# A change to a kernel

A Trainium2 kernel in Tile for eight cores. Each change is traced through the code before it is run; then its result is given, and at the end why.

## The inputs

From the reference program:

~~~python
kernel_name = 'mk_seq_preln_d1_jaxref_r8_34f60e'
_drawn_inputs = setup_float32
def setup_float32(seed: int=0):
    np.random.seed(seed)
    _w = jnp.asarray
    def _L0_attn_setup():
        import jax, jax.numpy as jnp
        import numpy as np
        EPS = 1e-05
        NUM_HEADS = 16
        FEATURE_DIM = 16
        CHUNK = 64
        def _phi(x):
            f = x.shape[-1]
            return (x[..., :, None] * x[..., None, :]).reshape(*x.shape[:-1], f * f)
        key = jax.random.key(0)
        ks = jax.random.split(key, 5)
        b, l, d = (4, 256, 128)
        h, f = (NUM_HEADS, FEATURE_DIM)
        hd = d // h
        scale = 0.02
        return {'hidden_states': jax.random.normal(ks[0], (b, l, d), jnp.float32), 'Wq': jax.random.normal(ks[1], (d, h * f), jnp.float32) * scale, 'Wk': jax.random.normal(ks[2], (d, h * f), jnp.float32) * scale, 'Wv': jax.random.normal(ks[3], (d, h * hd), jnp.float32) * scale, 'Wo': jax.random.normal(ks[4], (h * hd, d), jnp.float32) * scale}
    _L0_attn_in = _L0_attn_setup()
    def _L0_ffn_setup():
        import jax, jax.numpy as jnp
        import numpy as np
        B, S, D, E, K = (4, 256, 128, 8, 2)
        H = 4 * D
        key = jax.random.key(0)
        ks = jax.random.split(key, 4)
        sc = lambda n: 1.0 / np.sqrt(n)
        return {'x': jax.random.normal(ks[0], (B, S, D), jnp.float32), 'gate_w': jax.random.normal(ks[1], (D, E), jnp.float32) * sc(D), 'gate_b': jnp.zeros((E,), jnp.float32), 'w1': jax.random.normal(ks[2], (E, D, H), jnp.float32) * sc(D), 'b1': jnp.zeros((E, H), jnp.float32), 'w2': jax.random.normal(ks[3], (E, H, D), jnp.float32) * sc(H), 'b2': jnp.zeros((E, D), jnp.float32)}
    _L0_ffn_in = _L0_ffn_setup()
    _d = {'L0_attn_hidden_states': _L0_attn_in['hidden_states'], 'L0_attn_Wq': _L0_attn_in['Wq'], 'L0_attn_Wk': _L0_attn_in['Wk'], 'L0_attn_Wv': _L0_attn_in['Wv'], 'L0_attn_Wo': _L0_attn_in['Wo'], 'L0_ffn_gate_w': _L0_ffn_in['gate_w'], 'L0_ffn_gate_b': _L0_ffn_in['gate_b'], 'L0_ffn_w1': _L0_ffn_in['w1'], 'L0_ffn_b1': _L0_ffn_in['b1'], 'L0_ffn_w2': _L0_ffn_in['w2'], 'L0_ffn_b2': _L0_ffn_in['b2']}
    _x0 = _d['L0_attn_hidden_states']
    _d['L0_attn_hidden_states'] = jax.random.normal(jax.random.fold_in(jax.random.key(0), 1), (16, 256, 128), dtype=_x0.dtype)
    del _x0
    return _d
def setup_float32(seed=0):
    import zlib
    import numpy as np
    out = dict(_drawn_inputs(seed))
    spreads = {'L0_ffn_gate_b': (0.0, 0.1), 'L0_ffn_b1': (0.0, 0.1), 'L0_ffn_b2': (0.0, 0.1)}
    factors = {}
    for name, (base, spread) in spreads.items():
        noise = np.random.default_rng([zlib.crc32(name.encode()), seed]).standard_normal(out[name].shape)
        drawn = base * np.exp(spread * noise) if base else spread * noise
        out[name] = jnp.asarray(drawn.astype(out[name].dtype))
    for name, factor in factors.items():
        out[name] = (out[name] * factor).astype(out[name].dtype)
    return out
def setup_inputs():
    return {k: jnp.asarray(v).astype(jnp.bfloat16) for k, v in setup_float32(0).items()}
~~~

## The kernel

This version passes the check below.

~~~python
import concourse.bass as bass
import concourse.tile as tile
from concourse import mybir
from concourse.replica_groups import PhysicalAddress, get_dma_mask_from_physical, logical_to_physical_core_id
BF = mybir.dt.bfloat16
F32 = mybir.dt.float32
U16 = mybir.dt.uint16
F16 = mybir.dt.float16
I32 = mybir.dt.int32
ALU = mybir.AluOpType
ACTF = mybir.ActivationFunctionType
AX = mybir.AxisListType
LN_TINY = -87.3365
NS = 258
def input_shard_spec():
    return {"L0_attn_hidden_states": (("core_a", "core_b", "hbm"), None, None)}
def kernel(tc, ins, outs):
    nc = tc.nc
    x = ins["L0_attn_hidden_states"]
    Wq, Wk, Wv, Wo = (ins["L0_attn_" + n] for n in ("Wq", "Wk", "Wv", "Wo"))
    gw, gb = ins["L0_ffn_gate_w"], ins["L0_ffn_gate_b"]
    w1, b1, w2, b2 = (ins["L0_ffn_" + n] for n in ("w1", "b1", "w2", "b2"))
    out = outs[0]
    with (
        tc.sbuf_pool(name="const", bufs=1) as cp,
        tc.sbuf_pool(name="work", bufs=2) as wp,
        tc.psum_pool(name="pg0", bufs=2) as pg0,
        tc.psum_pool(name="pg1", bufs=2) as pg1,
        tc.psum_pool(name="ps", bufs=4) as ps,
    ):
        pgs = (pg0, pg1)
        nc.scalar.preload_act_table_set("natural_log_exp_and_others")
        x_sb = [cp.tile([128, 2, 128], BF, name=f"x{b}") for b in range(2)]
        wq_sb = cp.tile([128, 256], BF, name="wq")
        wk_sb = cp.tile([128, 256], BF, name="wk")
        wv_sb = cp.tile([128, 128], BF, name="wv")
        wo_sb = cp.tile([128, 136], BF, name="wo")
        gw_sb = cp.tile([128, 8], BF, name="gw")
        gb_sb = cp.tile([128, 8], BF, name="gb")
        last = cp.tile([8, 512], BF, name="last")
        nlast = cp.tile([8, 512], BF, name="nlast")
        nrow = tc.dram_tile([8, 512], BF, name="nrow")
        b2_sb = cp.tile([128, 128], BF, name="b2")
        w1_sb = cp.tile([128, 8, 512], BF, name="w1")
        w2_sb = cp.tile([128, 8, 4, 128], BF, name="w2")
        nc.sync.dma_start(out=x_sb[0][:], in_=x[0].rearrange("(p j) d -> p j d", j=2))
        nc.scalar.dma_start(out=wk_sb[:], in_=Wk[:, :])
        nc.sync.dma_start(out=x_sb[1][:], in_=x[1].rearrange("(p j) d -> p j d", j=2))
        nc.scalar.dma_start(out=wq_sb[:], in_=Wq[:, :])
        nc.scalar.dma_start(out=last[:], in_=w1[:, 127, :])
        nc.sync.dma_start(out=wv_sb[:], in_=Wv[:, :])
        nc.sync.dma_start(out=gw_sb[:], in_=gw[:, :])
        nc.sync.dma_start(out=wo_sb[:, 0:128], in_=Wo[:, :])
        nc.sync.dma_start(out=gb_sb[:], in_=gb[:].unsqueeze(0).to_broadcast([128, 8]))
        row = cp.tile([128, 1], I32, name="row")
        nc.gpsimd.iota(row[:], pattern=[[0, 1]], base=0, channel_multiplier=1)
        par_t = cp.tile([128, 2], F32, name="par")
        ident = cp.tile([128, 128], BF, name="ident")
        nc.gpsimd.memset(ident[:], 0.0)
        nc.gpsimd.affine_select(
            out=ident[:], in_=ident[:], compare_op=ALU.not_equal, fill=1.0, base=0, pattern=[[-1, 128]], channel_multiplier=1
        )
        eps_t = cp.tile([128, 1], F32, name="eps")
        nc.gpsimd.memset(eps_t[:], 1e-5)
        vbd = cp.tile([128, 2, 4, 8, 18], BF, name="vbd")
        nc.gpsimd.memset(vbd[:], 0.0)
        nc.gpsimd.memset(vbd[0:64, :, :, :, 16], 1.0)
        nc.gpsimd.memset(vbd[64:128, :, :, :, 17], 1.0)
        A1 = [cp.tile([128, 8, 512], BF, name=f"A1_{b}") for b in range(2)]
        A2 = [cp.tile([128, 8, 256], BF, name=f"A2_{b}") for b in range(2)]
        mask = cp.tile([128, 64], BF, name="mask")
        nc.gpsimd.memset(mask[:], 1.0)
        for hh in range(2):
            sl = mask[64 * hh : 64 * hh + 64, :]
            nc.gpsimd.affine_select(
                out=sl, in_=sl, compare_op=ALU.is_ge, fill=0.0, base=0, pattern=[[1, 64]], channel_multiplier=-1
            )
        for b in range(2):
            nc.gpsimd.memset(A1[b][:, :, 0:64], 0.0)
            nc.gpsimd.memset(A2[b][:, :, 0:64], 0.0)
        ones = cp.tile([128, 128], BF, name="ones")
        nones = cp.tile([128, 128], BF, name="nones")
        ntri = cp.tile([128, 128], BF, name="ntri")
        iota = cp.tile([128, 8], F32, name="iota")
        iotas = cp.tile([128, NS], F16, name="iotas")
        oh = cp.tile([128, 2, 2, 128], BF, name="oh")
        gc = cp.tile([128, 8], F32, name="gc")
        idg = cp.tile([128, 136], BF, name="idg")
        gch = idg[:, 128:136]
        gcl = cp.tile([128, 8], BF, name="gcl")
        gbf = cp.tile([128, 8], F32, name="gbf")
        woT = cp.tile([128, 128], BF, name="woT")
        no_sync = mybir.DependencyInfo(mybir.DependencyClass.NoSync, mybir.DependencyReason.SCHED_ONLY)
        class InOrder:
            def __init__(self, engine):
                self.engine, self.last = engine, None
            def note(self, ret):
                ins = ret.ins
                if self.last is not None:
                    tc.add_manual_dep(ins, self.last, no_sync, reason="program order")
                self.last = ins.name
            def __getattr__(self, name):
                fn = getattr(self.engine, name)
                def call(*args, **kw):
                    ret = fn(*args, **kw)
                    self.note(ret)
                    return ret
                return call
        V, A, G, T_ = InOrder(nc.vector), InOrder(nc.scalar), InOrder(nc.gpsimd), InOrder(nc.tensor)
        e127 = cp.tile([128, 1], F32, name="e127")
        V.tensor_scalar(out=e127[:], in0=row[:], scalar1=127, scalar2=None, op0=ALU.is_equal)
        V.tensor_scalar(out=row[:], in0=row[:], scalar1=16, scalar2=None, op0=ALU.bitwise_and)
        for a in range(2):
            V.tensor_scalar(
                out=par_t[:, a : a + 1], in0=row[:], scalar1=16 * a, scalar2=0.25, op0=ALU.is_equal, op1=ALU.mult
            )
        engines = {"V": V, "A": A, "G": G, "P": T_}
        hop = {("V", "V"): 0.125, ("A", "A"): 0.15, ("G", "G"): 0.06, ("P", "P"): 0.16}
        done = {}
        def weave(tasks):
            free = dict.fromkeys(engines, 0.0)
            tiling = "P"
            live = [[pen, g, next(g)] for pen, g in tasks]
            while live:
                best = None
                for t in live:
                    choices, deps = t[2]
                    deps = [d if isinstance(d[0], float) else done.get(d) for d in deps]
                    if any(d is None for d in deps):
                        continue
                    plans = []
                    for eng, dur, extra in choices:
                        mode = eng
                        if eng in "PS":
                            eng, dur = "P", dur + 0.1 * (mode != tiling)
                        start = max([free[eng]] + [d[0] + hop.get((d[1], eng), 0.18) for d in deps])
                        plans.append((start + dur + extra, start, eng, dur, mode))
                    _, start, eng, dur, mode = min(plans)
                    if best is None or start + t[0] < best[0]:
                        best = (start + t[0], start, eng, dur, mode, t)
                assert best is not None, [t[2] for t in live]
                _, start, eng, dur, mode, t = best
                tiling = mode if mode in "PS" else tiling
                if eng == "P":
                    fill(start - free[eng])
                free[eng] = start + dur
                try:
                    t[2] = t[1].send((start + dur, eng))
                except StopIteration:
                    live.remove(t)
        def on(eng, dur, *deps):
            return ((eng, dur, 0.0),), deps
        def either(n, *deps, extra=0.0):
            return (("A", a_us(n), 0.0), ("V", v_us(n), extra)), deps
        def either16(n, *deps):
            return (("A", a_us(n), 0.0), ("V", v_us(n, 0.52), 0.0)), deps
        def evac(tok, out, in_):
            (A.copy if tok[1] == "A" else V.tensor_copy)(out=out, in_=in_)
        def v_us(n, rate=1.04):
            return 0.065 + n * rate * 1e-3
        def a_us(n):
            return 0.055 + n * 0.833e-3
        FILL = (1.0, 0.8)
        W_NS = (0.53e-3, 0.57e-3)
        def loads():
            nc.gpsimd.memset(b2_sb[:], 0.0)
            for q in range(2):
                es = slice(4 * q, 4 * q + 4)
                nc.sync.dma_start(out=w1_sb[:, es, :], in_=w1[es].rearrange("e d h -> d e h"))
                if q == 0:
                    nc.sync.dma_start(out=b2_sb[0:8, :], in_=b2[:, :])
            nc.gpsimd.tensor_copy(out=idg[:, 0:128], in_=ident[:])
            nc.gpsimd.memset(ones[:], 1.0)
            nc.gpsimd.memset(nones[:], -1.0)
            nc.gpsimd.affine_select(
                out=ntri[:], in_=nones[:], compare_op=ALU.is_ge, fill=0.0, base=0, pattern=[[-1, 128]], channel_multiplier=1
            )
            nc.gpsimd.iota(iota[:], pattern=[[1, 8]], base=0, channel_multiplier=0, allow_small_or_imprecise_dtypes=True)
            nc.gpsimd.iota(iotas[:], pattern=[[1, NS]], base=-1, channel_multiplier=0, allow_small_or_imprecise_dtypes=True)
            nc.gpsimd.memset(oh[:], 0.0)
            for b in range(2):
                nc.gpsimd.memset(xs_t[b][:, :, 127:128], 0.0)
        xs_t = [cp.tile([128, 2, 128], BF, name=f"xs{b}") for b in range(2)]
        loads()
        def shift_w1():
            yield on("A", 0.49, (1.5, "D"))
            A.mul(out=nlast[:], in_=last[:], mul=-1.0)
            sp = InOrder(nc.sync)
            sp.dma_start(out=nrow[:, :], in_=nlast[:])
            for q in range(2):
                es = slice(4 * q, 4 * q + 4)
                sp.dma_start(out=w2_sb[:, es], in_=w2[es].rearrange("e (p h) d -> p e h d", h=4))
            yield on("G", 0.13, (5.0, "D"))
            G.tensor_copy(out=gbf[:], in_=gb_sb[:])
            for q in range(2):
                yield on("G", 0.55, (7.0 + 0.6 * q, "D"))
                es = slice(4 * q, 4 * q + 4)
                G.dma_start(out=w1_sb[:, es, :], in_=nrow[es, :].unsqueeze(0).to_broadcast([128, 4, 512]), accum_op=ALU.add)
            nc.sync.dma_start(out=w1_sb[127:128], in_=b1[:, :].unsqueeze(0))
        def gate_consts():
            t = yield on("P", 0.05, ("v", 1))
            tg = pg1.tile([128, 8], F32, name="g1")
            T_.matmul(tg[:], lhsT=ones[:], rhs=gw_sb[:], start=True, stop=True)
            t1 = yield on("V", 0.08, t)
            V.scalar_tensor_tensor(
                out=gc[:], in0=tg[:], scalar=-1.0 / 128, in1=gw_sb[:], op0=ALU.mult, op1=ALU.add
            )
            t = yield on("P", 0.11)
            tw = pg1.tile([128, 128], BF, name="g1")
            T_.transpose(tw[:], wo_sb[:, 0:128], ident[:])
            t1 = yield on("V", 0.08, t1)
            V.tensor_copy(out=gch, in_=gc[:])
            t2 = yield on("V", 0.13, t)
            V.tensor_copy(out=woT[:], in_=tw[:])
            t = yield on("V", 0.08, t1)
            V.tensor_tensor(out=gcl[:], in0=gc[:], in1=gch, op=ALU.subtract)
            t = yield on("P", 0.05, t2, t1)
            tg2 = pg1.tile([128, 8], F32, name="g1")
            T_.matmul(tg2[:], lhsT=woT[:], rhs=gch, start=True, stop=True)
            t = yield on("V", 0.08, t)
            V.tensor_copy(out=wo_sb[:, 128:136], in_=tg2[:])
            done[("gate",)] = t
        S = [{}, {}]
        every = [cp.tile([128, 7, 256], BF, name=f"every{b}") for b in range(2)]
        def stats(src, name, ready):
            st = wp.tile([128, 2, 6], F32, name=name + "st")
            mv = wp.tile([128, 2, 2], F32, name=name + "mv")
            ts = []
            for j in range(2):
                ts.append((yield on("V", 0.2, ready)))
                V.bn_stats(out=st[:, j, :], in_=src[:, j, :])
            for j in range(2):
                ts[j] = yield on("V", 0.075, *([ts[j]]))
                V.bn_aggr(out=mv[:, j, :], in_=st[:, j, :])
            lg = wp.tile([128, 2], F32, name=name + "lg")
            rs = wp.tile([128, 2], F32, name=name + "rs")
            t = yield on("A", 0.19, *(ts))
            A.activation(out=lg[:], in_=mv[:, :, 1], func=ACTF.Ln, bias=eps_t[:], scale=1.0)
            t = yield on("A", 0.095, t)
            A.activation(out=rs[:], in_=lg[:], func=ACTF.Exp, bias=0.0, scale=-0.5)
            return mv, rs, t
        def stage_qkv(b):
            st = S[b]
            mv, rs, t = yield from stats(x_sb[b], "l1", (-0.18 if b == 0 else 0.54, "D"))
            xn = wp.tile([128, 2, 128], BF, name="xn")
            tx = []
            for j in range(2):
                tx.append((yield on("V", 0.225, t)))
                V.tensor_scalar(
                    out=xn[:, j, :], in0=x_sb[b][:, j, :], scalar1=mv[:, j, 0:1], scalar2=rs[:, j : j + 1],
                    op0=ALU.subtract, op1=ALU.mult,
                )
            tp = pgs[b].tile([128, 4, 128], BF, name=f"g{b}")
            for j in range(2):
                t = yield on("P", 0.11, *([tx[j]]))
                T_.transpose(tp[:, j, :], xn[:, j, :], ident[:])
            t2 = yield on("P", 0.22)
            for j in range(2):
                T_.transpose(tp[:, 2 + j, :], x_sb[b][:, j, :], ident[:])
            t = yield on("V", 0.33, t2)
            xnT = wp.tile([128, 256], BF, name="xnT")
            V.tensor_copy(out=xnT[:].rearrange("d (p j) -> d j p", j=2), in_=tp[:, 0:2, :])
            qT = st["qT"] = wp.tile([128, 2, 256], BF, name="qT")
            kbd = st["kbd"] = wp.tile([128, 2, 4, 2, 64], BF, name="kbd")
            pks, tk = [], []
            tr = None
            for T in range(2):
                tk.append((yield on("P", 0.43, *([t] if tr is None else [t, tr]))))
                pk = pgs[b].tile([128, 2, 256], F32, name=f"g{b}")
                pks.append(pk)
                cs = slice(128 * T, 128 * T + 128)
                T_.matmul(pk[:, 0, :], lhsT=wk_sb[:, cs], rhs=xnT[:], start=True, stop=True)
                T_.matmul(pk[:, 1, :], lhsT=wq_sb[:, cs], rhs=xnT[:], start=True, stop=True)
                if T == 0:
                    tr = yield on("V", 0.2, t2)
                    xrT = st["xrT"] = wp.tile([128, 2, 128], BF, name="xrT")
                    V.tensor_copy(out=xrT[:], in_=tp[:, 2:4, :])
            pkv = [pk[:, 0, :].rearrange("p (i t) -> p i t", t=64) for pk in pks]
            yield on("V", 0.6, *([tk[0]]))
            V.tensor_tensor(
                out=kbd[:, 0], in0=pkv[0].unsqueeze(2).to_broadcast([128, 4, 2, 64]),
                in1=par_t[:].unsqueeze(1).unsqueeze(3).to_broadcast([128, 4, 2, 64]), op=ALU.mult,
            )
            for par in range(2):
                yield on("A", 0.36, *([tk[1]]))
                A.activation(out=kbd[:, 1, :, par, :], in_=pkv[1], func=ACTF.Copy, scale=par_t[:, par : par + 1])
            t0 = yield on("V", 0.33, *([tk[0]]))
            V.tensor_copy(out=qT[:, 0, :], in_=pks[0][:, 1, :])
            done["kq", b, 0] = t0
            t1 = yield on("A", 0.27, *([tk[1]]))
            A.copy(out=qT[:, 1, :], in_=pks[1][:, 1, :])
            done["kq", b, 1] = t1
            tv = yield on("P", 0.45, t0)
            pv = pgs[b].tile([128, 4, 8, 2, 8], F32, name=f"g{b}")
            for i in range(4):
                for hh in range(2):
                    T_.matmul(
                        pv[64 * hh : 64 * hh + 64, i], lhsT=xnT[:, 64 * i : 64 * i + 64], rhs=wv_sb[:], start=True, stop=True,
                    )
            done["pv", b] = tv
            st["pv"] = pv
        def stage_v(b):
            yield on("V", 0.33, ("pv", b))
            pv = S[b]["pv"]
            V.tensor_copy(out=vbd[0:64, b, :, :, 0:8], in_=pv[0:64, :, :, 0, :])
            t = yield on("V", 0.33, ("pv", b))
            V.tensor_copy(out=vbd[64:128, b, :, :, 8:16], in_=pv[64:128, :, :, 1, :])
            done["v", b] = t
        def score(b, T, s, i, dst):
            r = slice(32 * s, 32 * s + 32)
            T_.matmul(
                dst, lhsT=S[b]["kbd"][r, T, i].rearrange("r par t -> r (par t)"), rhs=S[b]["qT"][r, T, 64 * i : 256],
                start=True, stop=True, tile_position=(32 * s, 0),
            )
        def domask(ap, eng):
            n = ap.shape[1:]
            eng.tensor_tensor(
                out=ap, in0=ap, in1=mask[:].unsqueeze(1).unsqueeze(1).to_broadcast([128, n[0], n[1], 64]), op=ALU.mult
            )
        MASK_US = {"V": 0.2, "G": 0.64}
        def slot(k):
            return [("alloc", k // 2 * 2 - 1)] * (k > 1) + [("evac", n) for n in (k - 5, k - 4) if n >= 0]
        def square(b, k, dst, view, n):
            how = SQ[k]
            t = yield on("A", a_us(n), ("sc", k)) if how == "A" else on("V", v_us(n), ("sc", k))
            done["evac", k] = t
            src = view(S[b]["sc", k])
            if how == "A":
                A.activation(out=dst, in_=src, func=ACTF.Square)
            else:
                V.tensor_copy(out=dst, in_=src)
                if how == "V":
                    t = yield on("V", v_us(n, 0.52), t)
                else:
                    t = yield on("G", 0.1 + n * 2.3e-3, t)
                engines[how].tensor_tensor(out=dst, in0=dst, in1=dst, op=ALU.mult)
            return t
        def scores_wide(b, k, T, u):
            t = yield on("S", 0.33, ("kq", b, T), *slot(k + 1))
            banks = [ps.tile([128, 512], F32, name="sc") for _ in range(2)]
            for i, c0, c1 in ((0, 192, 448), (1, 0, 192)):
                for n in range(2):
                    score(b, T, 2 * u + n, i, banks[n][:, c0:c1])
            for n in range(2):
                done["alloc", k + n] = done["sc", k + n] = t
                S[b]["sc", k + n] = banks[n]
        def wide(b, k, T, s):
            t = yield from square(b, k, A1[b][:, 4 * T + s, 64:512], lambda sc: sc[:, 0:448], 448)
            done["s1", b, T, s] = t
        def wide_mask(b, T, u, m):
            t = yield on(m, MASK_US[m], ("s1", b, T, 2 * u), ("s1", b, T, 2 * u + 1))
            pr = slice(4 * T + 2 * u, 4 * T + 2 * u + 2)
            domask(A1[b][:, pr, 64:448].rearrange("p s (k c) -> p s k c", c=192)[:, :, :, 0:64], engines[m])
            done["A1", b, T, u] = t
        def scores_narrow(b, k, u):
            t = yield on("S", 0.3, ("kq", b, 0), ("kq", b, 1), *slot(k + 1))
            banks = [ps.tile([128, 512], F32, name="sc") for _ in range(2)]
            for T in range(2):
                for i, c0, c1 in ((2, 64, 192), (3, 0, 64)):
                    for n in range(2):
                        score(b, T, 2 * u + n, i, banks[n][:, 192 * T + c0 : 192 * T + c1])
            for n in range(2):
                done["alloc", k + n] = done["sc", k + n] = t
                S[b]["sc", k + n] = banks[n]
        def narrow(b, k, s, m):
            dst = A2[b][:].rearrange("p (T s) c -> p s T c", s=4)[:, s, :, 64:256]
            t = yield from square(b, k, dst, lambda sc: sc[:, 0:384].rearrange("p (T c) -> p T c", c=192), 384)
            t = yield on(m, MASK_US[m], t)
            domask(dst[:, :, 0:128].rearrange("p T (k c) -> p T k c", c=64), engines[m])
            done["A2", b, s] = t
        def stage_post(b):
            st = S[b]
            pav = None
            for p8 in range(8):
                deps = [("v", b), ("A1", b, p8 // 4, p8 % 4 // 2), ("A2", b, p8 % 4)] + [("gate",)] * b
                t = yield on("P", 0.17, *deps)
                first = pav is None
                if first:
                    pav = pgs[b].tile([128, 2, 8, 18], F32, name=f"g{b}")
                a1, a2 = A1[b][:, p8, :], A2[b][:, p8, :]
                for tt, lhs, i in (
                    (0, a1[:, 256:384], 0), (0, a1[:, 0:128], 1), (1, a1[:, 384:512], 0), (1, a1[:, 128:256], 1),
                    (1, a2[:, 128:256], 2), (1, a2[:, 0:128], 3),
                ):
                    T_.matmul(
                        pav[:, tt, p8, :], lhsT=lhs, rhs=vbd[:, b, i, p8, :], start=first, stop=True, skip_group_check=True
                    )
                    first = False
            done["av", b] = t
            den = wp.tile([128, 2, 16], F32, name="den")
            t = yield on("V", 0.1, t)
            V.tensor_scalar(
                out=den[:].rearrange("p t (a c) -> p t a c", c=2), in0=pav[:, :, :, 16:18], scalar1=1e-5, scalar2=None, op0=ALU.add
            )
            rec = wp.tile([128, 2, 16], F32, name="rec")
            t = yield on("V", 0.27, t)
            V.reciprocal(out=rec[:], in_=den[:])
            o = wp.tile([128, 2, 16, 8], BF, name="o")
            to = []
            for tt in range(2):
                to.append((yield on("V", 0.2, t)))
                V.tensor_tensor(
                    out=o[:, tt].rearrange("p (a c) e -> p a c e", c=2),
                    in0=pav[:, tt, :, 0:16].rearrange("p a (c e) -> p a c e", c=2),
                    in1=rec[:, tt, :].rearrange("p (a c) -> p a c", c=2).unsqueeze(3).to_broadcast([128, 8, 2, 8]),
                    op=ALU.mult,
                )
            po = pgs[b].tile([128, 2, 128], BF, name=f"g{b}")
            for tt in range(2):
                t = yield on("P", 0.11, *([to[tt]]))
                T_.transpose(po[:, tt, :], o[:, tt].rearrange("p a e -> p (a e)"), ident[:])
            oT = wp.tile([128, 256], BF, name="oT")
            t = yield either16(256, t)
            evac(t, oT[:].rearrange("d (t p) -> d t p", t=2), po[:])
            t = yield on("P", 0.5, t, ("gate",))
            oTv = st["oTv"] = oT[:].rearrange("d (p j) -> d p j", j=2)
            pw = pgs[b].tile([128, 2, 136], F32, name=f"g{b}")
            xrT = st["xrT"]
            for j in range(2):
                T_.matmul(pw[:, j, :], lhsT=oTv[:, :, j], rhs=wo_sb[:], start=True, stop=False, skip_group_check=True)
                T_.matmul(pw[:, j, :], lhsT=xrT[:, j, :], rhs=idg[:], start=False, stop=True, skip_group_check=True)
                T_.matmul(pw[:, j, 128:136], lhsT=xrT[:, j, :], rhs=gcl[:], start=False, stop=True, skip_group_check=True)
            tw = t
            mv2, rs2, trs = yield from stats(pw[:, :, 0:128], "l2", t)
            done["pw", b] = t
            st["pw"] = pw
            lg = wp.tile([128, 2, 8], F32, name="lgt")
            m8 = wp.tile([128, 2, 8], F32, name="m8")
            i8 = wp.tile([128, 2, 8], U16, name="i8")
            ts, tm = [], []
            for j in range(2):
                ts.append((yield on("V", 0.14, trs)))
                V.scalar_tensor_tensor(
                    out=lg[:, j, :], in0=pw[:, j, 128:136], scalar=rs2[:, j : j + 1], in1=gbf[:], op0=ALU.mult, op1=ALU.add
                )
            for j in range(2):
                tm.append((yield on("V", 0.08, *([ts[j]]))))
                V.max(m8[:, j, :], lg[:, j, :])
            done["lgt", b] = ts[1]
            st["mean"] = mv2
            dd = wp.tile([128, 2, 8], F32, name="dd")
            ex = wp.tile([128, 2, 8], F32, name="ex")
            sm = wp.tile([128, 2], F32, name="sm")
            td = yield on("V", 0.085, *tm)
            V.tensor_tensor(out=dd[:], in0=m8[:], in1=m8[:, :, 0:1].to_broadcast([128, 2, 8]), op=ALU.subtract)
            for j in range(2):
                ti = yield on("V", 0.08, tm[j])
                V.max_index(i8[:, j, :], m8[:, j, :], lg[:, j, :])
            te = yield on("A", 0.105, td)
            A.activation(out=ex[:], in_=dd[:], func=ACTF.Exp)
            idx = wp.tile([128, 2], F32, name="idx")
            ti = yield on("V", 0.07, ti, td)
            V.scalar_tensor_tensor(
                out=idx[:], in0=dd[:, :, 1], scalar=LN_TINY, in1=i8[:, :, 1], op0=ALU.is_gt, op1=ALU.mult
            )
            ti = yield on("V", 0.07, ti)
            V.tensor_tensor(out=idx[:], in0=idx[:], in1=i8[:, :, 0], op=ALU.max)
            idb = idx[:].unsqueeze(2).to_broadcast([128, 2, 8])
            iob = iota[:].unsqueeze(1).to_broadcast([128, 2, 8])
            le = wp.tile([128, 2, 8], BF, name="le")
            tl = yield on("V", 0.085, ti)
            V.tensor_tensor(out=le[:], in0=iob, in1=idb, op=ALU.is_ge)
            ohb = oh[:, b, :, 0:8]
            to = yield on("V", 0.085, ti)
            V.tensor_tensor(out=ohb, in0=iob, in1=idb, op=ALU.is_equal)
            tp = yield on("P", 0.26, tl, to)
            pp = pgs[b].tile([128, 3, 8], F32, name=f"g{b}")
            for k, (mats) in enumerate((((ntri, 0), (nones, 1)), ((ntri, 1),), ())):
                T_.matmul(pp[:, k, :], lhsT=ones[:], rhs=le[:, 0, :], start=(k == 0), stop=False, skip_group_check=True)
                T_.matmul(pp[:, k, :], lhsT=ones[:], rhs=le[:, 1, :], start=False, stop=True, skip_group_check=True)
                for m, j in mats:
                    T_.matmul(pp[:, k, :], lhsT=m[:], rhs=ohb[:, j, :], start=False, stop=True, skip_group_check=True)
            tsm = yield on("V", 0.085, te)
            V.tensor_reduce(out=sm[:], in_=ex[:], op=ALU.add, axis=AX.X)
            tsm = yield on("V", 0.08, tsm)
            V.reciprocal(out=sm[:], in_=sm[:])
            c = wp.tile([128, 2], F32, name="c")
            tc_ = yield on("V", 0.07, ti)
            V.tensor_tensor(out=c[:], in0=idx[:], in1=i8[:, :, 0], op=ALU.is_gt)
            tsm = yield on("V", 0.07, tsm)
            V.scalar_tensor_tensor(out=sm[:], in0=sm[:], scalar=-1.0, in1=rs2[:], op0=ALU.mult, op1=ALU.mult)
            tc_ = yield on("V", 0.07, tc_, te)
            V.scalar_tensor_tensor(out=c[:], in0=ex[:, :, 1], scalar=-1.0, in1=c[:], op0=ALU.add, op1=ALU.mult)
            wsc = wp.tile([128, 2], F32, name="wsc")
            tc_ = yield on("V", 0.07, tc_, tsm)
            V.scalar_tensor_tensor(out=wsc[:], in0=c[:], scalar=1.0, in1=sm[:], op0=ALU.add, op1=ALU.mult)
            tmp = wp.tile([128, 2, 8], F32, name="tmp")
            pos = wp.tile([128, 2], F32, name="pos")
            cnt = st["cnt"] = wp.tile([1, 8], I32, name="cnt")
            st["pos"] = pos
            Pw = wp.tile([128, 2, NS], BF, name="Pw")
            tP = []
            for j in range(2):
                tP.append((yield on("V", 0.08, tp)))
                V.scalar_tensor_tensor(
                    out=tmp[:, j, :], in0=pp[:, j, :], scalar=1.0, in1=ohb[:, j, :], op0=ALU.mult, op1=ALU.mult,
                    accum_out=pos[:, j : j + 1],
                )
            for j in range(2):
                tP[j] = yield on("V", 0.26, tP[j], tc_)
                V.tensor_scalar(
                    out=Pw[:, j, :], in0=iotas[:], scalar1=pos[:, j : j + 1], scalar2=wsc[:, j : j + 1],
                    op0=ALU.is_equal, op1=ALU.mult,
                )
            yield on("A", 0.05, tp)
            A.activation(out=cnt[:, 0:6], in_=pp[0:1, 2, 0:6], func=ACTF.Copy, bias=1.0, scale=1.0)
            tcnt = yield on("A", 0.05, tp)
            A.activation(out=cnt[:, 6:8], in_=pp[0:1, 2, 5:7], func=ACTF.Copy, bias=float(NS - 1), scale=-1.0)
            done["pos", b] = tP[1]
            xs = xs_t[b]
            px = pgs[b].tile([128, NS], F32, name=f"g{b}")
            for j in range(2):
                t = yield on("P", 0.12, tP[j], ("xs", b, j))
                T_.matmul(px[:], lhsT=xs[:, j, :], rhs=Pw[:, j, :], start=(j == 0), stop=(j == 1))
            xsT = st["xsT"] = wp.tile([128, NS], BF, name="xsT")
            t = yield (("A", 0.36, 0.0), ("V", 0.38, 0.0)), (t,)
            if t[1] == "A":
                A.activation(out=xsT[:], in_=px[:], func=ACTF.Identity, bias=e127[:], scale=1.0)
            else:
                V.tensor_scalar(out=xsT[:], in0=px[:], scalar1=e127[:], scalar2=None, op0=ALU.add)
            done["xsT", b] = t
            done["cnt", b] = tcnt
        def stage_ffn(b):
            st = S[b]
            yield on("P", 0.3, ("cnt", b))
            xsT, cnt = st["xsT"], st["cnt"]
            lds, vals = nc.values_load_multi_w_load_instructions(
                cnt[0:1, 0:8], engines=[mybir.EngineType.PE], min_val=1, max_val=NS - 1,
                skip_runtime_bounds_check_because="token counts plus one",
            )
            for ld in lds:
                T_.note(ld)
            srs = [nc.tensor.shape_register(8 * b + e) for e in range(8)]
            T_.move_shape(srs[0:4], [[(1, v)] for v in vals[0:4]])
            T_.move_shape(srs[4:8], [[(step, v)] for step, v in zip((1, 1, -1, -1), vals[4:8])])
            def cols(ap, e):
                return (ap[:, 0:NS] if e < 6 else ap[:, NS - 1 :: -1]).shape_from_register(srs[e])
            order = (5, 4, 3, 2, 1, 0, 6, 7)
            expect = dict(zip(order, (137, 91, 55, 27, 9, 1, 119, 64)))
            def w_us(es, n):
                return sum(n * max(0.026, expect[e] * W_NS[b]) for e in es)
            hT = wp.tile([128, 4, NS], BF, name="hT")
            w1v = w1_sb[:].rearrange("d e (p h) -> d e p h", h=4)
            st["hT"] = hT
            for h in range(4):
                n = 4 * b + h
                deps = [("alloc", 24) if n == 0 else ("w1", (n - 1) // 4, (n - 1) % 4)]
                deps.append(("evac", 21 + n) if n < 3 else ("hT", (n - 3) // 4, (n - 3) % 4))
                t = yield on("P", w_us(order, 1), ("xsT", b), *deps)
                if n in (3, 6):
                    waste.append(ps.tile([128, 512], F32, name="sc"))
                ph = ps.tile([128, 512], F32, name="sc")
                for e in order:
                    T_.matmul(
                        cols(ph[:, 0:NS], e), lhsT=w1v[:, e, :, h], rhs=cols(xsT[:], e),
                        start=True, stop=True, skip_group_check=True,
                    )
                done["w1", b, h] = t
                st["ph", h] = ph
            done["ffn", b] = t
            th = [("hT", b, h) for h in range(4)]
            py = []
            ty = []
            for q in range(2):
                for n, e in enumerate(order):
                    t = yield on("P", w_us((e,), 2), th[2 * q], th[2 * q + 1], *([("PT", b)] if q == 0 else []))
                    if n == 0:
                        py.append(pgs[b].tile([128, NS], F32, name=f"g{b}"))
                    for h in (2 * q, 2 * q + 1):
                        T_.matmul(
                            cols(py[q][:], e), lhsT=w2_sb[:, e, h, :], rhs=cols(hT[:, h, :], e),
                            start=(h == 2 * q), stop=True, skip_group_check=True,
                        )
                ty.append(t)
                if q == 0:
                    done["w2", b] = t
                    st["py"] = py[0]
            PT = st["PT"]
            yT = wp.tile([128, 256], BF, name="yT")
            t = yield on("V", 0.335, t, ("y0", b))
            V.tensor_tensor(out=yT[:], in0=py[1][:, 1:257], in1=st["y0"][:], op=ALU.add)
            pz = pgs[b].tile([128, 2, 128], BF, name=f"g{b}")
            ty = t
            t = yield on("P", 0.13, t)
            for cc in range(2):
                T_.transpose(pz[:, cc, :], yT[:, 128 * cc : 128 * cc + 128], ident[:])
            y = wp.tile([128, 2, 128], BF, name="y")
            t = yield either16(256, t)
            evac(t, y[:], pz[:])
            yield on("P", 0.39, ty)
            po = pgs[b].tile([128, 2, 128], F32, name=f"g{b}")
            for j in range(2):
                T_.matmul(
                    po[:, j, :], lhsT=st["oTv"][:, :, j], rhs=wo_sb[:, 0:128],
                    start=(j == 0), stop=False, skip_group_check=True,
                )
                T_.matmul(
                    po[:, j, :], lhsT=st["xrT"][:, j, :], rhs=idg[:, 0:128], start=False, stop=False, skip_group_check=True
                )
                T_.matmul(
                    po[:, j, :], lhsT=PT[:, 2, j, :], rhs=b2_sb[:], start=False, stop=False, skip_group_check=True
                )
            t = yield on("P", 0.25, t)
            for j in range(2):
                for cc in range(2):
                    T_.matmul(
                        po[:, j, :], lhsT=PT[:, cc, j, :], rhs=y[:, cc, :],
                        start=False, stop=(cc == 1), skip_group_check=True,
                    )
            mine = st["mine"] = cp.tile([128, 256], BF, name=f"mine{b}")
            t = yield either(256, t)
            evac(t, mine[:].rearrange("p (j d) -> p j d", j=2), po[:])
            done["mine", b] = t
        def stage_relu(b, h):
            st = S[b]
            t = yield either(NS, ("w1", b, h))
            out, in_ = st["hT"][:, h, :], st["ph", h][:, 0:NS]
            if t[1] == "A":
                A.activation(out=out, in_=in_, func=ACTF.Relu)
            else:
                V.tensor_scalar(out=out, in0=in_, scalar1=0.0, scalar2=None, op0=ALU.max)
            done["hT", b, h] = t
        waste = []
        def fill(gap):
            if not waste or ("w1", 1, 3) in done:
                return
            cold = ("pw", 1) not in done
            for i in range(int(gap * FILL[0] / 0.213 + 0.5) if cold else int(gap * FILL[1] / 0.11 + 0.5)):
                T_.matmul(waste[-1][:, 0:256], lhsT=ident[:], rhs=w2_sb[:, i % 8, 0:2, :], start=True, stop=True)
        def warm_up():
            t = yield on("P", 0.05, *slot(24))
            waste.append(ps.tile([128, 512], F32, name="sc"))
            done["alloc", 24] = t
            T_.matmul(waste[-1][:, 0:256], lhsT=ident[:], rhs=w2_sb[:, 0, 0:2, :], start=True, stop=True)
        def stage_y0(b):
            y0 = S[b]["y0"] = wp.tile([128, 256], F32, name="y0")
            t = yield either(256, ("w2", b))
            evac(t, y0[:], S[b]["py"][:, 1:257])
            done["y0", b] = t
        def stage_xs(b):
            eng = None
            for j in range(2):
                both = ("A", 0.25, 0.0), ("V", 0.32, 0.0)
                t = yield [c for c in both if eng in (None, c[0])], (("lgt", b),)
                eng = t[1]
                pw, mean, out = S[b]["pw"], S[b]["mean"][:, j, 0:1], xs_t[b][:, j, 0:127]
                if eng == "A":
                    A.activation(out=out, in_=pw[:, j, 0:127], func=ACTF.Identity, bias=mean, scale=-1.0)
                else:
                    V.tensor_scalar(
                        out=out, in0=pw[:, j, 0:127], scalar1=mean, scalar2=-1.0, op0=ALU.subtract, op1=ALU.mult
                    )
                done["xs", b, j] = t
        def stage_p(b):
            P = S[b]["P"] = wp.tile([128, 2, NS], BF, name="P")
            for j in range(2):
                t = yield (("V", 0.2, 0.0), ("G", 0.7, 0.0)), (("pos", b),)
                engines[t[1]].tensor_scalar(
                    out=P[:, j, :], in0=iotas[:], scalar1=S[b]["pos"][:, j : j + 1], scalar2=None, op0=ALU.is_equal
                )
            done["P", b] = t
        def stage_pt(b):
            st = S[b]
            t = yield on("P", 0.36, ("xsT", b), ("P", b))
            P = st["P"]
            pt = pgs[b].tile([128, 3, 2, 128], BF, name=f"g{b}")
            for cc in range(2):
                for j in range(2):
                    T_.transpose(pt[:, cc, j, :], P[:, j, 1 + 128 * cc : 129 + 128 * cc], ident[:])
            for j in range(2):
                T_.transpose(pt[:, 2, j, :], oh[:, b, j, :], ident[:])
            done["PT", b] = t
            PT = st["PT"] = wp.tile([128, 3, 2, 128], BF, name="PT")
            t = yield either16(768, t)
            evac(t, PT[:], pt[:])
        way = {
            "sq0": 0.0, "sq1": 0.0, "mk0": 0.21, "mk1": 0.34, "x2": 0.41, "qkv0": 0.22, "qkv1": 0.28, "sc0": 0.0,
            "sc1": 0.12, "v0": 0.15, "v1": 0.0, "gate": 0.0, "shift": 0.68, "post0": 0.0, "post1": 0.0, "ffn0": 0.02,
            "ffn1": 0.07, "relu0": 0.17, "relu1": 0.0, "pt0": 0.14, "pt1": 0.12, "warm": 0.39, "xs0": 0.0, "xs1":
            0.28, "p0": 0.45, "p1": 0.0, "y0": 0.23, "y1": 0.0,
        }
        MN, MW, SQ = "VVVGGGVG", "GVVVGGVV", "AVAVAAAAAAAVAAAAVAAAAVAA"
        pieces = []
        for b in range(2):
            k = 12 * b
            pen = way[f"sc{b}"]
            for u in range(2):
                pieces += [
                    (pen, scores_wide(b, k + 2 * u, 0, u)),
                    (pen, scores_narrow(b, k + 4 + 2 * u, u)),
                    (pen, scores_wide(b, k + 8 + 2 * u, 1, u)),
                ]
            pieces += [(way[f"sq{b}"], wide(b, k + n, 0, n)) for n in range(4)]
            pieces += [(way[f"sq{b}"], narrow(b, k + 4 + n, n, MN[4 * b + n])) for n in range(4)]
            pieces += [(way[f"sq{b}"], wide(b, k + 8 + n, 1, n)) for n in range(4)]
            pieces += [(way[f"mk{b}"], wide_mask(b, T, u, MW[4 * b + 2 * T + u])) for T in range(2) for u in range(2)]
        weave(
            [(way["qkv0"], stage_qkv(0)), (way["qkv1"], stage_qkv(1))]
            + pieces
            + [(way["v0"], stage_v(0)), (way["v1"], stage_v(1)), (way["gate"], gate_consts()), (way["shift"], shift_w1())]
            + [(way["post0"], stage_post(0)), (way["post1"], stage_post(1))]
            + [(way["ffn0"], stage_ffn(0)), (way["ffn1"], stage_ffn(1))]
            + [(way[f"relu{b}"], stage_relu(b, h)) for b in range(2) for h in range(4)]
            + [(0.0, warm_up())]
            + [(way[f"xs{b}"], stage_xs(b)) for b in range(2)]
            + [(way[f"y{b}"], stage_y0(b)) for b in range(2)]
            + [(way[f"p{b}"], stage_p(b)) for b in range(2)]
            + [(way["pt0"], stage_pt(0)), (way["pt1"], stage_pt(1))]
        )
        for b in range(2):
            G.memset(every[b][:], 0.0)
        outv = out.rearrange("(r b) (p j) d -> b p r (j d)", b=2, j=2)
        with tc.collective(
            replica_groups=[list(range(8))], shared_outs=[every[0][:], every[1][:]], sems=2
        ) as cc:
            for b in range(2):
                mine = S[b]["mine"]
                nc.sync.dma_start(out=outv[b, :, 0], in_=mine[:])
                for arm in tc.SwitchCoreId([mybir.EngineType.Pool], n=128):
                    rank = arm.logical % 8
                    chip = [logical_to_physical_core_id(arm.logical - rank + r) for r in range(8)]
                    masks = [get_dma_mask_from_physical(p, chip[0]) for p in chip[1:]]
                    if rank:
                        to = PhysicalAddress.from_phys(chip[0])
                        cc.remote_dma(
                            every[b][:, rank - 1, :], mine[:], remote_sem=cc.sems[b],
                            pid=to.pnc, routing_id=to.rid, dma_engine_mask=masks[rank - 1],
                        )
                    else:
                        cc.wait_entry_barrier(synchronizes=[every[b][:]])
                        cc.wait_inc(cc.sems[b], sum(m.bit_count() for m in masks), acquire=[every[b][:]])
                nc.sync.dma_start(out=outv[b, :, 1:8], in_=every[b][:])
~~~

## The check

Each version is built for the chip and then run in the instruction-level simulator with its race detector on. The run must end, and the outputs must be finite and agree with the reference within bounds. A version can fail by a data race, a semaphore race, a deadlock, NaN or inf, wrong values, a read of memory that it has not written, or a refusal by the build. The simulator fills memory that was never written with NaN and refuses most reads of bytes that still belong to an earlier tile. Tile gives a tile its slot at its first write; tiles of one tag take their slots in the order in which the code first writes them, while other ready work may be reordered; a deadlock over slots is found when the kernel is built. The race detector takes semaphore waits and drains, with what follows from them, as order. Queue order serves between TensorE's matmuls and transposes, except in the row-tile case below; on another engine it does not order a compute instruction's write after an earlier compute instruction's read, whatever the distance. It also counts as data races, when nothing orders them, two engines on one PSUM bank and 32-partition quadrant, reads included; two matmuls from different row tiles of one tiling mode into one bank and quadrant; and two Pool instructions in which different Q7 cores both read or both write the same 16 partitions, the cores being counted from each operand's start partition. A wait on an engine's compute instruction covers its earlier compute instructions. Most reads of SBUF or PSUM bytes last written under another tensor's name are refused, padding included.

## Change 1, to the kernel above

~~~diff
--- before.py
+++ after.py
@@ -114,6 +114,13 @@
             V.tensor_scalar(
                 out=par_t[:, a : a + 1], in0=row[:], scalar1=16 * a, scalar2=0.25, op0=ALU.is_equal, op1=ALU.mult
             )
+        way = {
+            "sq0": 0.0, "sq1": 0.75, "mk0": 0.0, "mk1": 0.49, "x2": 1.22, "qkv0": 0.0, "qkv1": 0.0, "sc0": 0.0,
+            "sc1": 0.0, "v0": 0.0, "v1": 0.37, "gate": 0.0, "shift": 0.51, "post0": 0.0, "post1": 0.0, "ffn0": 0.0,
+            "ffn1": 0.0, "relu0": 0.13, "relu1": 1.19, "pt0": 0.12, "pt1": 0.0, "warm": 0.97, "xs0": 0.91, "xs1":
+            0.0, "p0": 0.9, "p1": 1.56, "y0": 0.9, "y1": 1.3, "vx": 0.0, "xr0": 0.82, "xr1": 0.0,
+        }
+        MN, MW, SQ = "EEEEGEEE", "EEEEEEVE", "AVVAAGAAAVAAGAAAAAAAAAAA"
         engines = {"V": V, "A": A, "G": G, "P": T_}
         hop = {("V", "V"): 0.125, ("A", "A"): 0.15, ("G", "G"): 0.06, ("P", "P"): 0.16}
         done = {}
@@ -182,7 +189,7 @@
                 nc.gpsimd.memset(xs_t[b][:, :, 127:128], 0.0)
         xs_t = [cp.tile([128, 2, 128], BF, name=f"xs{b}") for b in range(2)]
         loads()
-        def shift_w1():
+        def negate_last():
             yield on("A", 0.49, (1.5, "D"))
             A.mul(out=nlast[:], in_=last[:], mul=-1.0)
             sp = InOrder(nc.sync)
@@ -190,7 +197,9 @@
             for q in range(2):
                 es = slice(4 * q, 4 * q + 4)
                 sp.dma_start(out=w2_sb[:, es], in_=w2[es].rearrange("e (p h) d -> p e h d", h=4))
-            yield on("G", 0.13, (5.0, "D"))
+            done["neg"] = (0.0, "D")
+        def shift_w1():
+            yield on("G", 0.13, (5.0, "D"), "neg")
             G.tensor_copy(out=gbf[:], in_=gb_sb[:])
             for q in range(2):
                 yield on("G", 0.55, (7.0 + 0.6 * q, "D"))
@@ -241,6 +250,12 @@
             return mv, rs, t
         def stage_qkv(b):
             st = S[b]
+            tr = yield on("P", 0.22, (-0.18 if b == 0 else 0.54, "D"))
+            tpr = pgs[b].tile([128, 2, 128], BF, name=f"g{b}")
+            for j in range(2):
+                T_.transpose(tpr[:, j, :], x_sb[b][:, j, :], ident[:])
+            st["tpr"] = tpr
+            done["tpr", b] = tr
             mv, rs, t = yield from stats(x_sb[b], "l1", (-0.18 if b == 0 else 0.54, "D"))
             xn = wp.tile([128, 2, 128], BF, name="xn")
             tx = []
@@ -250,31 +265,24 @@
                     out=xn[:, j, :], in0=x_sb[b][:, j, :], scalar1=mv[:, j, 0:1], scalar2=rs[:, j : j + 1],
                     op0=ALU.subtract, op1=ALU.mult,
                 )
-            tp = pgs[b].tile([128, 4, 128], BF, name=f"g{b}")
+            tp = pgs[b].tile([128, 2, 128], BF, name=f"g{b}")
             for j in range(2):
                 t = yield on("P", 0.11, *([tx[j]]))
                 T_.transpose(tp[:, j, :], xn[:, j, :], ident[:])
-            t2 = yield on("P", 0.22)
-            for j in range(2):
-                T_.transpose(tp[:, 2 + j, :], x_sb[b][:, j, :], ident[:])
-            t = yield on("V", 0.33, t2)
+            t = yield (("A", a_us(256), 0.0), ("V", 0.33, 0.0)), (t,)
             xnT = wp.tile([128, 256], BF, name="xnT")
-            V.tensor_copy(out=xnT[:].rearrange("d (p j) -> d j p", j=2), in_=tp[:, 0:2, :])
+            evac(t, xnT[:].rearrange("d (p j) -> d j p", j=2), tp[:])
             qT = st["qT"] = wp.tile([128, 2, 256], BF, name="qT")
             kbd = st["kbd"] = wp.tile([128, 2, 4, 2, 64], BF, name="kbd")
-            pks, tk = [], []
-            tr = None
+            pks, tk, tq = [], [], []
             for T in range(2):
-                tk.append((yield on("P", 0.43, *([t] if tr is None else [t, tr]))))
+                tk.append((yield on("P", 0.215, t, ("xrT", b))))
                 pk = pgs[b].tile([128, 2, 256], F32, name=f"g{b}")
                 pks.append(pk)
-                cs = slice(128 * T, 128 * T + 128)
-                T_.matmul(pk[:, 0, :], lhsT=wk_sb[:, cs], rhs=xnT[:], start=True, stop=True)
-                T_.matmul(pk[:, 1, :], lhsT=wq_sb[:, cs], rhs=xnT[:], start=True, stop=True)
-                if T == 0:
-                    tr = yield on("V", 0.2, t2)
-                    xrT = st["xrT"] = wp.tile([128, 2, 128], BF, name="xrT")
-                    V.tensor_copy(out=xrT[:], in_=tp[:, 2:4, :])
+                T_.matmul(pk[:, 0, :], lhsT=wk_sb[:, 128 * T : 128 * T + 128], rhs=xnT[:], start=True, stop=True)
+            for T in range(2):
+                tq.append((yield on("P", 0.215)))
+                T_.matmul(pks[T][:, 1, :], lhsT=wq_sb[:, 128 * T : 128 * T + 128], rhs=xnT[:], start=True, stop=True)
             pkv = [pk[:, 0, :].rearrange("p (i t) -> p i t", t=64) for pk in pks]
             yield on("V", 0.6, *([tk[0]]))
             V.tensor_tensor(
@@ -284,10 +292,10 @@
             for par in range(2):
                 yield on("A", 0.36, *([tk[1]]))
                 A.activation(out=kbd[:, 1, :, par, :], in_=pkv[1], func=ACTF.Copy, scale=par_t[:, par : par + 1])
-            t0 = yield on("V", 0.33, *([tk[0]]))
+            t0 = yield on("V", 0.33, tq[0])
             V.tensor_copy(out=qT[:, 0, :], in_=pks[0][:, 1, :])
             done["kq", b, 0] = t0
-            t1 = yield on("A", 0.27, *([tk[1]]))
+            t1 = yield on("A", 0.27, tq[1])
             A.copy(out=qT[:, 1, :], in_=pks[1][:, 1, :])
             done["kq", b, 1] = t1
             tv = yield on("P", 0.45, t0)
@@ -299,12 +307,19 @@
                     )
             done["pv", b] = tv
             st["pv"] = pv
+        def stage_xr(b):
+            t = yield either16(256, ("tpr", b))
+            xrT = S[b]["xrT"] = wp.tile([128, 2, 128], BF, name="xrT")
+            evac(t, xrT[:], S[b]["tpr"][:])
+            done["xrT", b] = t
         def stage_v(b):
-            yield on("V", 0.33, ("pv", b))
-            pv = S[b]["pv"]
-            V.tensor_copy(out=vbd[0:64, b, :, :, 0:8], in_=pv[0:64, :, :, 0, :])
-            t = yield on("V", 0.33, ("pv", b))
-            V.tensor_copy(out=vbd[64:128, b, :, :, 8:16], in_=pv[64:128, :, :, 1, :])
+            eng = None
+            for hh in range(2):
+                choices, deps = either(256, ("pv", b))
+                t = yield [c for c in choices if eng in (None, c[0])], deps
+                eng = t[1]
+                pr = slice(64 * hh, 64 * hh + 64)
+                evac(t, vbd[pr, b, :, :, 8 * hh : 8 * hh + 8], S[b]["pv"][pr, :, :, hh, :])
             done["v", b] = t
         def score(b, T, s, i, dst):
             r = slice(32 * s, 32 * s + 32)
@@ -317,7 +332,8 @@
             eng.tensor_tensor(
                 out=ap, in0=ap, in1=mask[:].unsqueeze(1).unsqueeze(1).to_broadcast([128, n[0], n[1], 64]), op=ALU.mult
             )
-        MASK_US = {"V": 0.2, "G": 0.64}
+        def mask_on(m):
+            return [c for c in (("V", 0.2, way["vx"]), ("G", 0.64, 0.0)) if m in ("E", c[0])]
         def slot(k):
             return [("alloc", k // 2 * 2 - 1)] * (k > 1) + [("evac", n) for n in (k - 5, k - 4) if n >= 0]
         def square(b, k, dst, view, n):
@@ -348,9 +364,9 @@
             t = yield from square(b, k, A1[b][:, 4 * T + s, 64:512], lambda sc: sc[:, 0:448], 448)
             done["s1", b, T, s] = t
         def wide_mask(b, T, u, m):
-            t = yield on(m, MASK_US[m], ("s1", b, T, 2 * u), ("s1", b, T, 2 * u + 1))
+            t = yield mask_on(m), (("s1", b, T, 2 * u), ("s1", b, T, 2 * u + 1))
             pr = slice(4 * T + 2 * u, 4 * T + 2 * u + 2)
-            domask(A1[b][:, pr, 64:448].rearrange("p s (k c) -> p s k c", c=192)[:, :, :, 0:64], engines[m])
+            domask(A1[b][:, pr, 64:448].rearrange("p s (k c) -> p s k c", c=192)[:, :, :, 0:64], engines[t[1]])
             done["A1", b, T, u] = t
         def scores_narrow(b, k, u):
             t = yield on("S", 0.3, ("kq", b, 0), ("kq", b, 1), *slot(k + 1))
@@ -365,8 +381,8 @@
         def narrow(b, k, s, m):
             dst = A2[b][:].rearrange("p (T s) c -> p s T c", s=4)[:, s, :, 64:256]
             t = yield from square(b, k, dst, lambda sc: sc[:, 0:384].rearrange("p (T c) -> p T c", c=192), 384)
-            t = yield on(m, MASK_US[m], t)
-            domask(dst[:, :, 0:128].rearrange("p T (k c) -> p T k c", c=64), engines[m])
+            t = yield mask_on(m), (t,)
+            domask(dst[:, :, 0:128].rearrange("p T (k c) -> p T k c", c=64), engines[t[1]])
             done["A2", b, s] = t
         def stage_post(b):
             st = S[b]
@@ -673,13 +689,6 @@
             PT = st["PT"] = wp.tile([128, 3, 2, 128], BF, name="PT")
             t = yield either16(768, t)
             evac(t, PT[:], pt[:])
-        way = {
-            "sq0": 0.0, "sq1": 0.0, "mk0": 0.21, "mk1": 0.34, "x2": 0.41, "qkv0": 0.22, "qkv1": 0.28, "sc0": 0.0,
-            "sc1": 0.12, "v0": 0.15, "v1": 0.0, "gate": 0.0, "shift": 0.68, "post0": 0.0, "post1": 0.0, "ffn0": 0.02,
-            "ffn1": 0.07, "relu0": 0.17, "relu1": 0.0, "pt0": 0.14, "pt1": 0.12, "warm": 0.39, "xs0": 0.0, "xs1":
-            0.28, "p0": 0.45, "p1": 0.0, "y0": 0.23, "y1": 0.0,
-        }
-        MN, MW, SQ = "VVVGGGVG", "GVVVGGVV", "AVAVAAAAAAAVAAAAVAAAAVAA"
         pieces = []
         for b in range(2):
             k = 12 * b
@@ -697,7 +706,8 @@
         weave(
             [(way["qkv0"], stage_qkv(0)), (way["qkv1"], stage_qkv(1))]
             + pieces
-            + [(way["v0"], stage_v(0)), (way["v1"], stage_v(1)), (way["gate"], gate_consts()), (way["shift"], shift_w1())]
+            + [(way[f"xr{b}"], stage_xr(b)) for b in range(2)]
+            + [(way["v0"], stage_v(0)), (way["v1"], stage_v(1)), (way["gate"], gate_consts()), (way["shift"], shift_w1()), (0.0, negate_last())]
             + [(way["post0"], stage_post(0)), (way["post1"], stage_post(1))]
             + [(way["ffn0"], stage_ffn(0)), (way["ffn1"], stage_ffn(1))]
             + [(way[f"relu{b}"], stage_relu(b, h)) for b in range(2) for h in range(4)]
~~~

### Trace

1. Hunks in order.
 - `way`, `MN`, `MW`, `SQ` move above `weave` with new values, an "E" letter, and keys vx, xr0, xr1.
 - `shift_w1` splits into `negate_last` (nlast, nrow, w2_sb) and `shift_w1` (gbf, w1_sb), tied by `done["neg"]`.
 - `stage_qkv` gains PSUM tile `tpr` (tag g{b}). `tp` shrinks to [128,2,128], the xnT evacuation may use A or V, and the matmuls run K0, K1, Q0, Q1.
 - `qT` copies wait on `tq`.
 - New `stage_xr` writes `xrT`. `stage_v` picks A or V.
 - `MASK_US` becomes `mask_on`; `wide_mask` and `narrow` use it.
 - The old tables are removed, and the `weave` list gains xr0, xr1 and `negate_last`.

2. Python shape of the yields. `SQ` is AVVAAGAAAVAA plus GAAAAAAAAAAA, which is 24 letters; `MN` and `MW` have 8 each. `mask_on("E")` gives both triples, and "G" or "V" gives one. The dep `"neg"` is a string: `d[0]` is "n", not a float, so `done.get("neg")` is used and returns `(0.0, "D")`. Its setting comes in the same send that ends `negate_last`. `("tpr", b)` and `("xrT", b)` resolve the same way. In `stage_v`, `eng in (None, c[0])` keeps both choices on the first trip and one on the second. Every `way` key used exists.

3. Can `weave` stall? `stage_qkv` publishes `("tpr", b)` before its first stats yield, `stage_xr` needs only that, and K0 needs `("xrT", b)`. The penalty 0.82 on xr0 delays a pick but never excludes it, so the assert is not reached here.

4. Slots of g0 and g1, two banks each. The order of first writes is tpr, tp, pk0, pk1, pv. pk0 and pk1 need tpr and tp released; tpr's only reader is `evac(t, xrT[:], S[b]["tpr"][:])`, emitted before K0 through `("xrT", b)`, and tp's reader is the xnT evacuation, whose `t` K0 awaits. pv needs pk0 or pk1 released: their readers, on V and A, are all emitted earlier in the same generator. In g1, `tg` follows `("v", 1)`, hence pv, and the readers of pk0, pk1 and pv are all emitted before it. No emitted instruction here waits for one emitted later.

5. Banks of pk. Each pk is 2*256*4 = 2048 bytes, one bank. Does V read pk0's K half while Q0 writes the other half? Q0 and Q1 are emitted before `V.tensor_tensor(out=kbd[:, 0]...`. Tile orders same-bank accesses of two engines within a tensor, so V follows Q0. pk0 is read by V only, pk1 by A only. Q0's start flag clears K0's written-bits, not its data, as the Trainium skill's PSUM page says; nothing accumulates on K0, so its values stand.

6. `tpr` and `tp` hold bf16 transposes, 256 unit-step elements, so all pairs are aligned. A or V reads bf16 PSUM legally. A's strided bf16 write of xnT goes to SBUF and covers all 256 columns. `xrT` has two wp slots and two allocations, each written whole before `stage_post` reads `st["xrT"]`, since that stage descends from qkv's `kq` and `pv`.

7. `stage_v` on A: partitions 64–127 in and out, the same start, SBUF bf16 destination. The zero and one fill of vbd was traced earlier on Pool. Both halves use one engine.

8. Squares on G at k=5 and k=12. V copies the score to SBUF first and `done["evac", k]` follows that copy, so the ps slot is freed without Pool. Pool then multiplies dst by itself, SBUF only. A G mask after a G square on A2 has the same start partition 0, so core k meets its own partitions, and Tile tracks the overlap. Legal and ordered.

9. `negate_last` earlier. nrow is written before `shift_w1` reads it, because its first yield needs "neg". w2_sb is read by `warm_up`, which needs `slot(24)`: alloc 23 and evac 19, 20. The model puts `negate_last` near 1.7 us with penalty 0, far earlier.

10. Question: can `stage_ffn` read w1_sb, or post read gbf, before `shift_w1` is emitted? No dep names it. Keys are about 5.2+0.51, then 7.2+0.51 and 7.8+0.51, or free[G]+0.51. Masks of b=1 carry 0.49 and win ties on G, but an E mask moves to V when G is backed up, and there are only 16 masks in all. ffn(0) starts after all b=0 masks, then post0's av, softmax, gate and px chain, several microseconds beyond. Emission of the shift before that is expected; the exact clock cannot be run in full here.

11. Question: xs0 = 0.91; may px be emitted before xs j=1 reads pw? px j=0 needs only `("xs", b, 0)`. If Pw is already ready, px j=0 has key xs0_end+0.18 against xs0_end+0.91. pw then still holds its slot, but px can take pp's, whose readers are all emitted before px in the same generator. Besides, lgt precedes Pw by a long V chain, so xs usually goes first. That px goes first is possible, not shown.

12. Later slots. pt is before py0 through `("PT", b)`, and pz follows py0's reader through `("y0", b)`. The ffn ps tiles wait on `evac` or `hT`: tile 28 follows warm's 24, tile 33 follows 29 through hT(0,3). The new penalties change picks, not these deps.

13. Values. Rounding to bf16 before squaring now hits k=1,2,5,9,12 instead of 1,3,11,16,21: the same count and kind. The K/Q arithmetic is unchanged.

14. Weighing. No certain fault appears. The riskiest new access is pk0 and pk1 taking the banks of tpr and tp, closed by `yield on("P", 0.215, t, ("xrT", b))`. The remaining doubt is a slot cycle from the new penalties or a late shift (step 10). The forecast is that the version passes.

Verdict before the run: it passes the check (chance of passing: 80 in 100).

### Result

The version passed the check.

## Why change 1 passed

A near version read memory that it had not written, or went out of bounds:

~~~text
concourse.bass_interp.WorkerFailure: Worker process crashed during simulation: 1 (exit code 1), 2 (exit code 1), 3 (exit code 1), 4 (exit code 1), 5 (exit code 1), 6 (exit code 1), 7 (exit code 1), 8 (exit code 1)
Worker 1 raised RuntimeError: Attempt to read data for sbuf tensor w2_125 (id: 18) accessed memory that's uninitialized
(The other workers' errors are in this exception's `raised`, and on stderr.)
~~~

From that version to this one:

~~~diff
--- before.py
+++ after.py
@@ -116,10 +116,10 @@
             )
         way = {
-            "sq0": 0.0, "sq1": 0.0, "mk0": 0.0, "mk1": 0.09, "x2": 0.62, "qkv0": 0.0, "qkv1": 0.0, "sc0": 0.0, "sc1":
-            0.0, "v0": 0.13, "v1": 0.05, "gate": 0.0, "shift": 0.94, "post0": 0.0, "post1": 0.0, "ffn0": 0.0, "ffn1":
-            0.0, "relu0": 0.26, "relu1": 0.0, "pt0": 0.01, "pt1": 0.0, "warm": 0.0, "xs0": 0.0, "xs1": 0.42, "p0":
-            0.92, "p1": 0.0, "y0": 0.22, "y1": 0.0, "vx": 0.25, "xr0": 0.0, "xr1": 0.65,
+            "sq0": 0.0, "sq1": 0.75, "mk0": 0.0, "mk1": 0.49, "x2": 1.22, "qkv0": 0.0, "qkv1": 0.0, "sc0": 0.0,
+            "sc1": 0.0, "v0": 0.0, "v1": 0.37, "gate": 0.0, "shift": 0.51, "post0": 0.0, "post1": 0.0, "ffn0": 0.0,
+            "ffn1": 0.0, "relu0": 0.13, "relu1": 1.19, "pt0": 0.12, "pt1": 0.0, "warm": 0.97, "xs0": 0.91, "xs1":
+            0.0, "p0": 0.9, "p1": 1.56, "y0": 0.9, "y1": 1.3, "vx": 0.0, "xr0": 0.82, "xr1": 0.0,
         }
-        MN, MW, SQ = "GEEGEGGE", "GVGEVEVV", "GAVAAAVAAAVAAGAVAAAAAAAA"
+        MN, MW, SQ = "EEEEGEEE", "EEEEEEVE", "AVVAAGAAAVAAGAAAAAAAAAAA"
         engines = {"V": V, "A": A, "G": G, "P": T_}
         hop = {("V", "V"): 0.125, ("A", "A"): 0.15, ("G", "G"): 0.06, ("P", "P"): 0.16}
@@ -190,5 +190,5 @@
         xs_t = [cp.tile([128, 2, 128], BF, name=f"xs{b}") for b in range(2)]
         loads()
-        def shift_w1():
+        def negate_last():
             yield on("A", 0.49, (1.5, "D"))
             A.mul(out=nlast[:], in_=last[:], mul=-1.0)
@@ -198,5 +198,7 @@
                 es = slice(4 * q, 4 * q + 4)
                 sp.dma_start(out=w2_sb[:, es], in_=w2[es].rearrange("e (p h) d -> p e h d", h=4))
-            yield on("G", 0.13, (5.0, "D"))
+            done["neg"] = (0.0, "D")
+        def shift_w1():
+            yield on("G", 0.13, (5.0, "D"), "neg")
             G.tensor_copy(out=gbf[:], in_=gb_sb[:])
             for q in range(2):
@@ -706,5 +708,5 @@
             + pieces
             + [(way[f"xr{b}"], stage_xr(b)) for b in range(2)]
-            + [(way["v0"], stage_v(0)), (way["v1"], stage_v(1)), (way["gate"], gate_consts()), (way["shift"], shift_w1())]
+            + [(way["v0"], stage_v(0)), (way["v1"], stage_v(1)), (way["gate"], gate_consts()), (way["shift"], shift_w1()), (0.0, negate_last())]
             + [(way["post0"], stage_post(0)), (way["post1"], stage_post(1))]
             + [(way["ffn0"], stage_ffn(0)), (way["ffn1"], stage_ffn(1))]
~~~

The easiest place to break is the first read of `w2_sb` by `warm_up`. `weave` emits instructions in pick order; a read emitted before its DMA has no earlier write to depend on.

In the near version that DMA sat behind `A.mul` in `shift_w1`, whose key was A's start plus 0.94, while `sq1` was 0.0. A ready b=1 square on A therefore beat it whenever A was busy. `warm_up` needs `slot(24)`: alloc 23 and evac 19 and 20, both A squares there, so nothing made it follow the DMA. The message names `w2_125` as uninitialized; it does not name the reader, but `warm_up`'s matmul is the first that the code can emit: `fill` needs `waste`, and `stage_ffn` needs `("alloc", 24)`, which only `warm_up` sets.

Here `(0.0, negate_last())` carries the mul and the `w2_sb` DMAs. Its key is max(free A, 1.5 + 0.18). Squares 19 and 20 are still on A, now with `sq1` 0.75, so once A is free past 1.68 neither can be picked first. The DMA is emitted before `slot(24)` is met, and Tile's dependency on the write does the rest. `fill` reads `w2_sb` only after `waste` is set.

The rule comes from the code's `best` comparison and the message. `"neg"` separately keeps the `nrow` write before its read.

On a chip. No chip run of this version is shown, and a pass in the simulator leaves that open.

The trace in hindsight. The forecast was right. Step 9 decided it: it found the reader and its condition, evac 19 and 20. Its "near 1.7 us" is only the earliest start, 1.5 + 0.18; A's load was guessed, and the ordering against `sq1` 0.75 was not drawn.

Step 10 is false at "Masks of b=1 carry 0.49": only the four wide ones do. The four narrow masks run in tasks weighted `sq1`, 0.75, and lose to 0.51.

The pass settles the doubts of step 14 for this schedule: the shift was emitted in time, and no slot cycle arose. Both rested on a clock not run in full.

To carry over. When a greedy emitter sets program order by penalties, check for each buffer that its writing DMA is emitted before its first reader by a dependency or by a key that the reader's prerequisites cannot beat; a task that shares a busy engine can be held back past its reader.
